# Five-sweep fused four-layer GNN kernel: paired-layer block accumulation, hand-written semaphores on all engines, resident operands, in-kernel degree sums

A Trainium2 kernel in raw Bass, reviewed for correctness before it was run.

## The reference

~~~python
import numpy as np
import jax
import jax.numpy as jnp
def _softmax(x, axis=-1):
    return jax.nn.softmax(x, axis=axis)
def _gelu(x):
    return jax.nn.gelu(x, approximate=True)
def _silu(x):
    return jax.nn.silu(x)
def _sigmoid(x):
    return jax.nn.sigmoid(x)
def _layernorm(x, axis=-1, eps=1e-05):
    m = jnp.mean(x, axis=axis, keepdims=True)
    v = jnp.var(x, axis=axis, keepdims=True)
    return (x - m) / jnp.sqrt(v + eps)
def _scatter_add(tgt, idx, src, axis=0):
    return tgt.at[idx].add(src)
def _segment_sum(src, seg, n):
    return jax.ops.segment_sum(src, seg, n)
kernel_name = 'mk_adj_preln_d4_adj_r2_058dcc'
def setup_inputs(seed: int=0):
    np.random.seed(seed)
    _w = jnp.asarray
    def _rec_inputs():
        import jax
        import jax.numpy as jnp
        _gk = jax.random.key(seed)
        x = -0.000929 + 1 * jax.random.normal(jax.random.fold_in(_gk, 1), (8192, 64), jnp.float32)
        _a = jax.random.bernoulli(jax.random.fold_in(_gk, 2), 0.00195312, (8192, 8192))
        _a = jnp.logical_or(_a, jnp.eye(8192, dtype=bool))
        _af = _a.astype(jnp.float32)
        _af = _af * jax.random.uniform(jax.random.fold_in(_gk, 3), (8192, 8192), jnp.float32, 0.05, 1)
        adj = _af
        return (x, adj)
    x, adj = _rec_inputs()
    def _L0_gnn_setup():
        import jax, jax.numpy as jnp
        import numpy as np
        HOP = 2
        N = 8192
        HIDDEN = 64
        key = jax.random.key(seed)
        k1, k2, k3 = jax.random.split(key, 3)
        user_embs = jax.random.normal(k1, (N, HIDDEN), dtype=jnp.float32)
        adj = jax.random.uniform(k2, (N, N), dtype=jnp.float32)
        limit = float(np.sqrt(6.0 / (2 * HIDDEN + HIDDEN)))
        W = jax.random.uniform(k3, (HOP, 2 * HIDDEN, HIDDEN), dtype=jnp.float32, minval=-limit, maxval=limit)
        return {'user_embs': user_embs, 'adj': adj, 'W': W}
    _L0_gnn_all = _L0_gnn_setup()
    _L0_gnn_in = {k: v for k, v in _L0_gnn_all.items() if k in ('W',)}
    del _L0_gnn_all
    def _L1_gnn_setup():
        import jax, jax.numpy as jnp
        import numpy as np
        N = 8192
        IN_F = 64
        OUT_F = 64
        key = jax.random.key(seed)
        k_x, k_adj, k_w = jax.random.split(key, 3)
        x = jax.random.normal(k_x, (N, IN_F), dtype=jnp.float32)
        adj = jax.random.uniform(k_adj, (N, N), dtype=jnp.float32)
        std = float(np.sqrt(2.0 / (IN_F + OUT_F)))
        weight = jax.random.normal(k_w, (IN_F, OUT_F), dtype=jnp.float32) * std
        bias = jnp.zeros((OUT_F,), dtype=jnp.float32)
        return {'x': x, 'adj': adj, 'weight': weight, 'bias': bias}
    _L1_gnn_all = _L1_gnn_setup()
    _L1_gnn_in = {k: v for k, v in _L1_gnn_all.items() if k in ('weight', 'bias')}
    del _L1_gnn_all
    def _L2_gnn_setup():
        import jax, jax.numpy as jnp
        import numpy as np
        P_DROP = 0.1
        key = jax.random.key(seed)
        k1, k2, k3 = jax.random.split(key, 3)
        N, D = (8192, 64)
        x = jax.random.normal(k1, (N, D), dtype=jnp.float32)
        adj = jax.random.uniform(k2, (N, N), dtype=jnp.float32)
        u = jax.random.uniform(k3, (N, D), dtype=jnp.float32)
        return {'x': x, 'adj': adj, 'u': u}
    _L2_gnn_all = _L2_gnn_setup()
    _L2_gnn_in = {k: v for k, v in _L2_gnn_all.items() if k in ('u',)}
    del _L2_gnn_all
    def _L3_gnn_setup():
        import jax, jax.numpy as jnp
        import numpy as np
        N = 8192
        F = 64
        O = 64
        key = jax.random.key(seed)
        k1, k2, k3 = jax.random.split(key, 3)
        features = jax.random.normal(k1, (N, F), dtype=jnp.float32)
        adj = jax.random.uniform(k2, (N, N), dtype=jnp.float32)
        W = jax.random.normal(k3, (O, 2 * F), dtype=jnp.float32)
        return {'features': features, 'adj': adj, 'W': W}
    _L3_gnn_all = _L3_gnn_setup()
    _L3_gnn_in = {k: v for k, v in _L3_gnn_all.items() if k in ('W',)}
    del _L3_gnn_all
    return {'x': x, 'adj': adj, 'L0_gnn_W': _L0_gnn_in['W'], 'L1_gnn_weight': _L1_gnn_in['weight'], 'L1_gnn_bias': _L1_gnn_in['bias'], 'L2_gnn_u': _L2_gnn_in['u'], 'L3_gnn_W': _L3_gnn_in['W']}
def reference(x, adj, L0_gnn_W, L1_gnn_weight, L1_gnn_bias, L2_gnn_u, L3_gnn_W):
    import jax
    import jax.numpy as jnp
    def _L0_gnn_ref(user_embs, adj, W):
        import jax, jax.numpy as jnp
        import numpy as np
        HOP = 2
        N = 8192
        HIDDEN = 64
        x = user_embs
        for k in range(HOP):
            agg = adj @ x
            x = jnp.tanh(jnp.concatenate([agg, x], axis=1) @ W[k])
        return x
    def _L1_gnn_ref(x, adj, weight, bias):
        import jax, jax.numpy as jnp
        import numpy as np
        N = 8192
        IN_F = 64
        OUT_F = 64
        support = jnp.matmul(x, weight)
        output = jnp.matmul(adj, support)
        return output + bias
    def _L2_gnn_ref(x, adj, u):
        import jax, jax.numpy as jnp
        import numpy as np
        P_DROP = 0.1
        keep = (u >= P_DROP).astype(x.dtype)
        x_drop = x * keep / (1.0 - P_DROP)
        return jnp.matmul(adj, x_drop)
    def _L3_gnn_ref(features, adj, W):
        import jax, jax.numpy as jnp
        import numpy as np
        N = 8192
        F = 64
        O = 64
        deg = jnp.sum(adj, axis=1, keepdims=True)
        neigh = adj @ features / (deg + 1.0)
        data = jnp.concatenate([features, neigh], axis=-1)
        return data @ W.T
    h = jnp.maximum(_layernorm(x, axis=-1), 0.0)
    x = x + _L0_gnn_ref(h, adj, L0_gnn_W)
    h = jnp.maximum(_layernorm(x, axis=-1), 0.0)
    x = x + _L1_gnn_ref(h, adj, L1_gnn_weight, L1_gnn_bias)
    h = jnp.maximum(_layernorm(x, axis=-1), 0.0)
    x = x + _L2_gnn_ref(h, adj, L2_gnn_u)
    h = jnp.maximum(_layernorm(x, axis=-1), 0.0)
    x = x + _L3_gnn_ref(h, adj, L3_gnn_W)
    return x
_drawn_inputs = setup_inputs
def setup_inputs(seed=0):
    import zlib
    import numpy as np
    out = dict(_drawn_inputs(seed))
    spreads = {'L1_gnn_bias': (0.0, 0.444)}
    factors = {}
    for name, (base, spread) in spreads.items():
        noise = np.random.default_rng([zlib.crc32(name.encode()), seed]).standard_normal(out[name].shape)
        drawn = base * np.exp(spread * noise) if base else spread * noise
        out[name] = jnp.asarray(drawn.astype(out[name].dtype))
    for name, factor in factors.items():
        out[name] = (out[name] * factor).astype(out[name].dtype)
    return out
~~~

## The kernel

A first version; none has passed the check yet.

The kernel runs all four pre-norm graph layers (five products with `adj`) in one launch, in fp32. It sweeps the 16×16 grid of adjacency blocks, in alternating directions for sweeps 1 to 4, with sweep 5 in the direction of sweep 4. A block whose next-layer operand already exists serves two layers at once through a 128-wide stationary operand, and the next layer's share is parked in `partial`. Degrees are summed on the Vector engine while sweep 1 streams, four diagonal blocks stay in SBUF, and the other blocks pass through an eight-slot ring. PE, ACT and the Vector engine walk one shared `SCHEDULE`, and all engines synchronise by counting semaphores.

~~~python
import concourse.bass as bass
from concourse import mybir
from contextlib import ExitStack
N = 8192
F = 64
P = 128
BLOCK = 512
NB = N // BLOCK
TPB = BLOCK // P
NT = N // P
SWEEPS = 5
GROUP = 16
NGROUPS = NT // GROUP
RING = 8
KEPT = 4
DEG_LEAD = 3
EPS = 1e-5
P_DROP = 0.1
WITH_OWN_OPERAND = (1, 2, 5)
class Row:
    def __init__(self, r):
        self.r = r
        self.sweep = r // NB + 1
        at = r % NB
        upwards = self.sweep % 2 == 0 or self.sweep == SWEEPS
        self.i = NB - 1 - at if upwards else at
        self.half = (self.sweep - 1) % 2
        i = self.i
        if self.sweep == 1:
            self.single, self.double = list(range(i, NB)), list(range(i))
        elif self.sweep == SWEEPS:
            self.single, self.double = list(range(i, -1, -1)), []
        elif self.sweep % 2 == 0:
            self.single, self.double = [i], list(range(NB - 1, i, -1))
        else:
            self.single, self.double = [i], list(range(i))
        self.own = self.sweep in WITH_OWN_OPERAND
ROWS = [Row(r) for r in range(SWEEPS * NB)]
ROW_OF = {(row.sweep, row.i): row for row in ROWS}
def partial_from_before(row):
    return row.sweep > 1 and bool(ROW_OF[row.sweep - 1, row.i].double)
def make_schedule():
    order, number = [], 0
    for row in ROWS:
        before = ROWS[row.r - 1] if row.r else None
        blocks = [(j, "single") for j in row.single] + [(j, "double") for j in row.double]
        post_at = {1: 5}.get(row.sweep, 1)
        if row.r % NB == 0 and row.sweep in (2, 3, 4):
            post_at = 0
        post_at = min(post_at, len(blocks))
        for n, (j, kind) in enumerate(blocks):
            if before and n == post_at:
                order.append(("post", before))
            order.append(("block", row, j, kind, number))
            number += 1
            if n == 0 and row.own:
                order.append(("turn", row))
            if row.sweep == 1 and row.r and n == 10:
                order.append(("degree", before))
        if before and post_at == len(blocks):
            order.append(("post", before))
        if row.r == NB:
            order.append(("degree", before))
    order.append(("post", ROWS[-1]))
    return order
SCHEDULE = make_schedule()
BLOCKS = [e for e in SCHEDULE if e[0] == "block"]
def place_blocks():
    places, in_ring, seen = [], 0, set()
    for _, row, j, _, _ in BLOCKS:
        if row.i == j and j < KEPT:
            places.append(("kept", j, j not in seen))
            seen.add(j)
        else:
            places.append(("ring", in_ring, True))
            in_ring += 1
    return places
PLACES = place_blocks()
RING_ORDER = [n for n, place in enumerate(PLACES) if place[0] == "ring"]
def is_last_single(row, j):
    return j == row.single[-1]
def used_with(row, kind):
    last = (row.single if kind == "single" else row.double)[-1]
    return 1 + next(number for _, of, j, _, number in BLOCKS if of is row and j == last)
def rows_with_doubles(r):
    return sum(bool(row.double) for row in ROWS[: r + 1])
def rows_with_own(r):
    return sum(row.own for row in ROWS[: r + 1])
def gnn_kernel(nc, adj, x, w_both, w_own, bias, u, identity, ones, out):
    f32 = mybir.dt.float32
    ALU = mybir.AluOpType
    ACT = mybir.ActivationFunctionType
    ctx = ExitStack()
    with ctx:
        def sb(name, shape):
            return ctx.enter_context(nc.sbuf_tensor(name, shape, f32))
        def bank(name):
            return ctx.enter_context(nc.psum_tensor(name, [P, BLOCK], f32))
        def sem(name):
            return ctx.enter_context(nc.semaphore(name))
        ring = sb("ring", [P, RING, TPB * BLOCK])
        kept = sb("kept", [P, KEPT, TPB * BLOCK])
        operand = sb("operand", [P, NT, 2 * F])
        partial = sb("partial", [P, NB, BLOCK])
        resid = sb("resid", [P, NT, F])
        w_both_sb = sb("w_both_sb", [P, SWEEPS, F])
        w_own_sb = sb("w_own_sb", [P, 2, F])
        bias_sb = sb("bias_sb", [P, F])
        ident = sb("ident", [P, P])
        ones_sb = sb("ones_sb", [P, 1])
        sums = sb("sums", [P, 2, BLOCK])
        own_t = sb("own_t", [P, 2, BLOCK])
        deg_part = sb("deg_part", [P, 2, 2 * BLOCK])
        deg_plus = sb("deg_plus", [P, TPB])
        rdeg = sb("rdeg", [P, NT])
        tanh_out = sb("tanh_out", [P, 2, TPB, F])
        u_in = sb("u_in", [P, 2, TPB, F])
        keep = sb("keep", [P, TPB, F])
        centred = sb("centred", [P, GROUP, F])
        stats = sb("stats", [P, GROUP, 6])
        moments = sb("moments", [P, GROUP, 2])
        sd = sb("sd", [P, GROUP])
        rsd = sb("rsd", [P, GROUP])
        eps = sb("eps", [P, 1])
        result = sb("result", [P, 2, TPB, F])
        double_acc = [bank(f"double_acc{i}") for i in range(2)]
        single_acc = [bank(f"single_acc{i}") for i in range(2)]
        natural = [bank(f"natural{i}") for i in range(2)]
        turn_acc = bank("turn_acc")
        deg_acc = bank("deg_acc")
        slot_loaded = [sem(f"slot_loaded{i}") for i in range(RING)]
        kept_loaded = [sem(f"kept_loaded{i}") for i in range(KEPT)]
        x_loaded = [sem(f"x_loaded{i}") for i in range(NGROUPS)]
        consts_loaded = sem("consts_loaded")
        u_loaded = [sem(f"u_loaded{i}") for i in range(2)]
        out_stored = [sem(f"out_stored{i}") for i in range(2)]
        eps_set = sem("eps_set")
        blocks_used = sem("blocks_used")
        turned = sem("turned")
        posted = sem("posted")
        deg_summed = sem("deg_summed")
        step = sem("step")
        deg_added = sem("deg_added")
        singles_taken = sem("singles_taken")
        sums_ready = sem("sums_ready")
        natural_taken = sem("natural_taken")
        deg_taken = sem("deg_taken")
        var_ready = sem("var_ready")
        first_ready = sem("first_ready")
        norm_ready = sem("norm_ready")
        others_taken = sem("others_taken")
        partial_saved = sem("partial_saved")
        own_ready = sem("own_ready")
        tanh_ready = sem("tanh_ready")
        sd_ready = sem("sd_ready")
        def stream_of(number):
            where, k, _ = PLACES[number]
            held = kept[:, k, :] if where == "kept" else ring[:, k % RING, :]
            return held.rearrange("p (t i) -> p t i", t=TPB)
        def wait_loaded(eng, number):
            where, k, _ = PLACES[number]
            if where == "kept":
                eng.wait_ge(kept_loaded[k], 16)
            else:
                eng.wait_ge(slot_loaded[k % RING], 16 * (k // RING + 1))
        def wait_operand(eng, sweep, j):
            if sweep == 1:
                eng.wait_ge(first_ready, j * TPB // GROUP + 1)
            elif sweep == 2:
                eng.wait_ge(tanh_ready, ROW_OF[1, j].r + 1)
            else:
                eng.wait_ge(norm_ready, ROW_OF[sweep - 1, j].r + 1 - NB)
        def tiles(i):
            return slice(i * TPB, (i + 1) * TPB)
        def half_of(half):
            return slice(half * F, (half + 1) * F)
        block = ctx.enter_context(nc.Block())
        @block.sync
        def _(sp):
            for number, (_, row, j, _, _) in enumerate(BLOCKS):
                where, k, fresh = PLACES[number]
                if where == "kept":
                    if fresh:
                        sp.dma_start(kept[:, k, :], adj[row.i, j]).then_inc(kept_loaded[k], 16)
                    continue
                if k >= RING:
                    last = RING_ORDER[k - RING]
                    sp.wait_ge(blocks_used, last + 1)
                    if last < NB * NB:
                        sp.wait_ge(deg_added, last + 1)
                sp.dma_start(ring[:, k % RING, :], adj[row.i, j]).then_inc(slot_loaded[k % RING], 16)
        @block.gpsimd
        def _(pool):
            for row in ROWS:
                if row.sweep == 4 - 1:
                    if row.r % NB >= 2:
                        pool.wait_ge(norm_ready, row.r - 2 + 1 - NB)
                    pool.dma_start(u_in[:, row.r % 2], u[:, tiles(row.i), :]).then_inc(u_loaded[row.r % 2], 16)
                if row.sweep == SWEEPS:
                    pool.wait_ge(natural_taken, row.r + 1 - 2 * NB)
                    pool.dma_start(out[:, tiles(row.i), :], result[:, row.r % 2]).then_inc(out_stored[row.r % 2], 16)
            for s in out_stored:
                pool.wait_ge(s, 16 * NB // 2)
        @block.tensor
        def _(pe):
            waited = {}
            def wait_new(semaphore, value):
                if waited.get(semaphore.name, 0) < value:
                    waited[semaphore.name] = value
                    pe.wait_ge(semaphore, value)
            class Waits:
                wait_ge = staticmethod(wait_new)
            def singles(row, j, number):
                acc = single_acc[row.r % 2]
                if j == row.single[0] and row.r >= 2:
                    wait_new(singles_taken, row.r - 1)
                    wait_new(others_taken, row.r - 1)
                stream = stream_of(number)
                for t in range(TPB):
                    column = t % 2
                    last = nc.tensor.matmul(
                        acc[half_of(column), :], operand[:, j * TPB + t, half_of(row.half)], stream[:, t, :],
                        start=j == row.single[0] and t < 2, stop=is_last_single(row, j) and t >= 2)
                return last
            def doubles(row, j, number):
                acc = double_acc[row.r % 2]
                if j == row.double[0] and row.r >= 2 and rows_with_doubles(row.r - 2):
                    wait_new(sums_ready, rows_with_doubles(row.r - 2))
                    wait_new(partial_saved, rows_with_doubles(row.r - 2))
                stream = stream_of(number)
                for t in range(TPB):
                    last = nc.tensor.matmul(
                        acc[:, :], operand[:, j * TPB + t, :], stream[:, t, :],
                        start=j == row.double[0] and t == 0, stop=j == row.double[-1] and t == TPB - 1)
                return last
            def turn(row):
                wait_operand(Waits, row.sweep, row.i)
                if rows_with_own(row.r) > 1:
                    wait_new(own_ready, rows_with_own(row.r) - 1)
                for t in range(TPB):
                    last = nc.tensor.matmul(
                        turn_acc[half_of(row.half), t * P:(t + 1) * P],
                        operand[:, row.i * TPB + t, half_of(row.half)], ident[:, :], start=True, stop=True)
                last.then_inc(turned, 1)
            def post(row):
                if row.double:
                    wait_new(sums_ready, rows_with_doubles(row.r))
                else:
                    wait_new(singles_taken, row.r + 1)
                wait_new(others_taken, row.r + 1)
                if row.own:
                    wait_new(own_ready, rows_with_own(row.r))
                if row.r >= 2:
                    before = ROWS[row.r - 2]
                    if before.sweep <= 2:
                        wait_new(tanh_ready, before.r + 1)
                    else:
                        wait_new(natural_taken, before.r + 1 - 2 * NB)
                acc = natural[row.r % 2]
                mixed = row.own and row.sweep != SWEEPS
                for t in range(TPB):
                    cut = slice(t * P, (t + 1) * P)
                    last = nc.tensor.matmul(
                        acc[:, t * F:(t + 1) * F], sums[:, row.r % 2, cut], w_both_sb[:, row.sweep - 1, :],
                        start=True, stop=not mixed)
                    if row.own:
                        to = (t + (0 if mixed else TPB)) * F
                        last = nc.tensor.matmul(
                            acc[:, to:to + F], own_t[half_of(row.half), row.r % 2, cut],
                            w_own_sb[half_of(row.half), row.sweep // SWEEPS, :], start=not mixed, stop=True)
                last.then_inc(posted, 1)
            def degree(row):
                wait_new(deg_added, (row.r + 1) * NB)
                if row.r:
                    wait_new(deg_taken, row.r)
                for t in range(TPB):
                    for s in range(2):
                        at = s * BLOCK + t * P
                        last = nc.tensor.matmul(
                            deg_acc[:, t:t + 1], deg_part[:, row.r % 2, at:at + P], ones_sb[:, :],
                            start=s == 0, stop=s == 1)
                last.then_inc(deg_summed, 1)
            wait_new(consts_loaded, 16 * 5)
            for what, row, *rest in SCHEDULE:
                if what == "block":
                    j, kind, number = rest
                    wait_operand(Waits, row.sweep, j)
                    if kind == "double":
                        wait_operand(Waits, row.sweep + 1, j)
                    wait_loaded(pe, number)
                    last = (singles if kind == "single" else doubles)(row, j, number)
                    last.then_inc(blocks_used, 1)
                elif what == "turn":
                    turn(row)
                elif what == "post":
                    post(row)
                else:
                    degree(row)
        @block.scalar
        def _(act):
            for g in range(NGROUPS):
                cut = slice(g * GROUP, (g + 1) * GROUP)
                act.dma_start(resid[:, cut, :], x[:, cut, :]).then_inc(x_loaded[g], 16)
            for to, of in ((w_both_sb, w_both), (w_own_sb, w_own), (bias_sb, bias), (ident, identity), (ones_sb, ones)):
                act.dma_start(to[:], of[:]).then_inc(consts_loaded, 16)
            deviations = [0]
            def deviation(n):
                deviations[0] += 1
                act.wait_ge(var_ready, deviations[0])
                nc.scalar.activation(sd[:, 0:n], moments[:, 0:n, 1], ACT.Sqrt, bias=eps[:, 0:1]).then_inc(sd_ready, 1)
            act.wait_ge(eps_set, 1)
            for g in range(NGROUPS):
                deviation(GROUP)
            for what, row, *rest in SCHEDULE:
                slot = row.r % 2
                if what == "block":
                    j, kind, _ = rest
                    if kind == "single" and is_last_single(row, j):
                        act.wait_ge(blocks_used, used_with(row, "single"))
                        other = half_of(1 - row.half)
                        nc.scalar.copy(sums[other, slot, :], single_acc[slot][other, :]).then_inc(others_taken, 1)
                    if kind == "double" and j == row.double[-1]:
                        act.wait_ge(blocks_used, used_with(row, "double"))
                        other = half_of(1 - row.half)
                        nc.scalar.copy(partial[other, row.i, :], double_acc[slot][other, :]).then_inc(partial_saved, 1)
                elif what == "turn":
                    act.wait_ge(turned, rows_with_own(row.r))
                    own = half_of(row.half)
                    nc.scalar.copy(own_t[own, slot, :], turn_acc[own, :]).then_inc(own_ready, 1)
                elif what == "post":
                    if row.sweep <= 2:
                        act.wait_ge(posted, row.r + 1)
                        got = natural[slot][:, 0:TPB * F].rearrange("p (t f) -> p t f", t=TPB)
                        to = operand[:, tiles(row.i), F:2 * F] if row.sweep == 1 else tanh_out[:, slot]
                        nc.scalar.activation(to, got, ACT.Tanh).then_inc(tanh_ready, 1)
                    if row.sweep in (2, 3, 4):
                        deviation(TPB)
        @block.vector
        def _(dve):
            steps = [0]
            def link(instruction):
                steps[0] += 1
                instruction.then_inc(step, 1)
                dve.wait_ge(step, steps[0])
            norms = [0]
            def normalize(values, n):
                for t in range(n):
                    last = nc.vector.bn_stats(stats[:, t, :], values[:, t, :])
                link(last)
                for t in range(n):
                    last = nc.vector.bn_aggr(moments[:, t, :], stats[:, t, :])
                last.then_inc(var_ready, 1)
                norms[0] += 1
                dve.wait_ge(sd_ready, norms[0])
                link(nc.vector.reciprocal(rsd[:, 0:n], sd[:, 0:n]))
                for t in range(n):
                    last = nc.vector.tensor_scalar(centred[:, t, :], values[:, t, :], moments[:, t, 0:1],
                                                   rsd[:, t:t + 1], ALU.subtract, ALU.mult)
                link(last)
            def first_operand(g):
                dve.wait_ge(x_loaded[g], 16)
                cut = slice(g * GROUP, (g + 1) * GROUP)
                normalize(resid[:, cut, :], GROUP)
                nc.vector.tensor_scalar_max(operand[:, cut, 0:F], centred[:, :, :], 0.0).then_inc(first_ready, 1)
            def add_degrees(number, row, j):
                acc = deg_part[:, row.r % 2, :]
                where, k, _ = PLACES[number]
                data = kept[:, k, :] if where == "kept" else ring[:, k % RING, :]
                if number % NB == 0 and row.r >= 2:
                    dve.wait_ge(deg_summed, row.r - 1)
                wait_loaded(dve, number)
                if number % NB == 0:
                    nc.vector.tensor_tensor(acc, data[:, 0:2 * BLOCK], data[:, 2 * BLOCK:], ALU.add)\
                        .then_inc(deg_added, 1)
                else:
                    link(nc.vector.tensor_tensor(acc, acc, data[:, 0:2 * BLOCK], ALU.add))
                    nc.vector.tensor_tensor(acc, acc, data[:, 2 * BLOCK:], ALU.add).then_inc(deg_added, 1)
                dve.wait_ge(deg_added, number + 1)
            def take_singles(row):
                dve.wait_ge(blocks_used, used_with(row, "single"))
                own = half_of(row.half)
                to, got = sums[own, row.r % 2, :], single_acc[row.r % 2][own, :]
                if partial_from_before(row):
                    dve.wait_ge(partial_saved, rows_with_doubles(ROW_OF[row.sweep - 1, row.i].r))
                    nc.vector.tensor_tensor(to, got, partial[own, row.i, :], ALU.add).then_inc(singles_taken, 1)
                else:
                    nc.vector.tensor_copy(to, got).then_inc(singles_taken, 1)
            def take_doubles(row):
                dve.wait_ge(blocks_used, used_with(row, "double"))
                dve.wait_ge(singles_taken, row.r + 1)
                own = half_of(row.half)
                to = sums[own, row.r % 2, :]
                nc.vector.tensor_tensor(to, double_acc[row.r % 2][own, :], to, ALU.add).then_inc(sums_ready, 1)
            def take_degrees(row):
                dve.wait_ge(deg_summed, row.r + 1)
                link(nc.vector.tensor_scalar_add(deg_plus[:, :], deg_acc[:, 0:TPB], 1.0))
                nc.vector.reciprocal(rdeg[:, tiles(row.i)], deg_plus[:, :]).then_inc(deg_taken, 1)
            def finish(row):
                slot, k = row.r % 2, row.r % NB
                got = natural[slot][:, 0:TPB * F].rearrange("p (t f) -> p t f", t=TPB)
                value = resid[:, tiles(row.i), :]
                if row.sweep == 2:
                    dve.wait_ge(tanh_ready, row.r + 1)
                    link(nc.vector.tensor_tensor(value, value, tanh_out[:, slot], ALU.add))
                if row.sweep == 3:
                    dve.wait_ge(u_loaded[slot], 16 * (k // 2 + 1))
                    dve.wait_ge(consts_loaded, 16 * 5)
                    nc.vector.tensor_scalar(keep[:, :, :], u_in[:, slot], P_DROP, 1.0 / (1.0 - P_DROP),
                                            ALU.is_ge, ALU.mult)
                    with_bias = bias_sb[:, :].unsqueeze(1).to_broadcast([P, TPB, F])
                    link(nc.vector.tensor_tensor(value, value, with_bias, ALU.add))
                if row.sweep in (3, 4):
                    dve.wait_ge(posted, row.r + 1)
                    nc.vector.tensor_tensor(value, got, value, ALU.add).then_inc(natural_taken, 1)
                    dve.wait_ge(natural_taken, row.r + 1 - 2 * NB)
                if row.sweep in (2, 4):
                    normalize(value, TPB)
                    nc.vector.tensor_scalar_max(operand[:, tiles(row.i), 0:F], centred[:, 0:TPB, :], 0.0)\
                        .then_inc(norm_ready, 1)
                if row.sweep == 3:
                    normalize(value, TPB)
                    nc.vector.scalar_tensor_tensor(operand[:, tiles(row.i), F:2 * F], centred[:, 0:TPB, :], 0.0,
                                                   keep[:, :, :], ALU.max, ALU.mult).then_inc(norm_ready, 1)
                if row.sweep == SWEEPS:
                    dve.wait_ge(posted, row.r + 1)
                    own = natural[slot][:, TPB * F:2 * TPB * F].rearrange("p (t f) -> p t f", t=TPB)
                    link(nc.vector.tensor_tensor(value, own, value, ALU.add))
                    if k >= 2:
                        dve.wait_ge(out_stored[slot], 16 * (k // 2))
                    for t in range(TPB):
                        at = row.i * TPB + t
                        last = nc.vector.scalar_tensor_tensor(result[:, slot, t], got[:, t, :], rdeg[:, at:at + 1],
                                                              value[:, t, :], ALU.mult, ALU.add)
                    last.then_inc(natural_taken, 1)
            nc.vector.memset(eps[:, :], EPS).then_inc(eps_set, 1)
            ahead = iter(e for e in BLOCKS if e[1].sweep == 1)
            def add_next_degrees():
                for _, row, j, _, number in ahead:
                    if number < NB and number * TPB % GROUP == 0:
                        first_operand(number * TPB // GROUP)
                    add_degrees(number, row, j)
                    return
            for _ in range(DEG_LEAD):
                add_next_degrees()
            for what, row, *rest in SCHEDULE:
                if what == "block":
                    add_next_degrees()
                    j, kind, _ = rest
                    if kind == "single" and is_last_single(row, j):
                        take_singles(row)
                    if kind == "double" and j == row.double[-1]:
                        take_doubles(row)
                elif what == "post":
                    if row.sweep > 1:
                        finish(row)
                elif what == "degree":
                    take_degrees(row)
def kernel(x, adj, L0_gnn_W, L1_gnn_weight, L1_gnn_bias, L2_gnn_u, L3_gnn_W):
    import numpy as np
    from concourse import bacc
    from concourse.bass_utils import run_bass_kernel_spmd
    def by_partition(a):
        return np.ascontiguousarray(np.asarray(a).reshape(NT, P, F).transpose(1, 0, 2))
    w0, w1 = np.asarray(L0_gnn_W)
    w3 = np.asarray(L3_gnn_W).T
    eye = np.eye(F, dtype=np.float32)
    both = [w0[:F], w1[:F], np.asarray(L1_gnn_weight), eye, w3[F:]]
    arrays = {
        "adj": np.ascontiguousarray(
            np.asarray(adj).reshape(NB, BLOCK, NB, TPB, P).transpose(0, 2, 4, 3, 1)
        ).reshape(NB, NB, P, TPB * BLOCK),
        "x": by_partition(x),
        "w_both": np.ascontiguousarray(np.stack([np.concatenate([w, w]) for w in both], axis=1)),
        "w_own": np.ascontiguousarray(np.stack([np.concatenate([w0[F:], w1[F:]]), np.concatenate([w3[:F], w3[:F]])], axis=1)),
        "bias": np.ascontiguousarray(np.broadcast_to(np.asarray(L1_gnn_bias), (P, F))),
        "u": by_partition(L2_gnn_u),
        "identity": np.eye(P, dtype=np.float32),
        "ones": np.ones((P, 1), np.float32),
    }
    nc = bacc.Bacc("TRN2", target_bir_lowering=False, num_devices=1)
    aps = {name: nc.dram_tensor("in_" + name, a.shape, mybir.dt.float32, kind="ExternalInput").ap()
           for name, a in arrays.items()}
    aps["out"] = nc.dram_tensor("out_rows", (P, NT, F), mybir.dt.float32, kind="ExternalOutput").ap()
    gnn_kernel(nc, **aps)
    got = run_bass_kernel_spmd(nc, [{"in_" + name: a for name, a in arrays.items()}], core_ids=[0])
    rows = got.results[0]["out_rows"]
    return np.ascontiguousarray(np.asarray(rows).transpose(1, 0, 2)).reshape(N, F)
~~~

## The check

The check is the build for the chip, then a run in the instruction-level simulator with its race detector on. The run must end, and the outputs must be finite and agree with the reference within bounds. The ways it can end:

A. it passes
B. a data race: two accesses to the same memory (SBUF, PSUM or DRAM) that nothing orders, a PSUM bank conflict among them
C. a semaphore race: a wait that different increments can meet, or an increment or clear that is not ordered with a wait and can change what the wait sees
D. deadlock or hang: instructions wait on each other for ever, whether the build finds the cycle, the simulator stops, or the run times out
E. NaN or inf turns up in an output or on the way
F. wrong values: finite, but they differ from the reference by more than the check allows
G. a read of memory that was never written or still holds another tile's data, or an access out of bounds
H. the build refuses the kernel: no space, an operand or instruction that the hardware rules do not allow, or a check of the builder such as low-precision accumulation
I. the chip stops the program with an error

## The review, before the run

**Coverage.** Sweep 2 row i adds sweep 1's `partial` (j<i), single [i] and doubles j>i. Sweeps 3 and 4 mirror this. Sweep 5 adds j>i from `partial` and singles i..0. The rows without a partial (i=0, 15, 0, 15 in sweeps 2 to 5) are those `partial_from_before` excludes. Halves alternate 0,1,0,1,0, so `other` in one sweep is `own` in the next. Host layouts and stacked weights match, including `w_own_sb[..., row.sweep // SWEEPS, :]`.

**Space.** SBUF adds up to 211,352 bytes per partition, against about 212,992 usable by the Trainium skill's SBUF page. It fits with about 1.6 KB spare. PSUM uses exactly eight banks. About 40 semaphores are used.

**Ring.** Load k waits for `blocks_used` and, in sweep 1, `deg_added` of `RING_ORDER[k - RING]`. Each slot has its own semaphore, and its previous load was waited for before reuse. At event n DVE needs block n+3, whose load needs PE past about n-5 or n-6. PE never waits for a DVE event later than its own position, so there is no cycle.

**Startup.** ACT's four initial deviations need `first_operand(3)`, which DVE reaches at event 9. By then PE has no direct wait on an ACT compute instruction, because row 0's turn has no wait for `own_ready`.

**Counts.**
- `tanh_ready` ends at 32, `norm_ready` at 48, `natural_taken` at 48, and `var_ready` and `sd_ready` at 52. The offsets `- NB` and `- 2 * NB` match.
- `deg_added` rises once per block in both branches of `add_degrees` and ends at 256.
- `out_stored` ends at 128 each, which is `16 * NB // 2`.
- `consts_loaded` is only awaited at its full 80.

**Buffer reuse.**
- `sums` and `own_t`: row r writes follow `blocks_used` or `turned` of row r, and PE issues those after `post(r-2)`.
- `single_acc` waits for both takers at r-1. `double_acc` waits for `sums_ready` and `partial_saved` at `rows_with_doubles(row.r - 2)`.
- `natural` waits for `tanh_ready` or `natural_taken` of r-2.
- `tanh_out`: PE's `post(r+2)` waits for a DVE take that follows `finish(r)`.
- `deg_part` waits for `deg_summed` at r-1. `deg_acc` waits for `deg_taken`.
- `operand`: `finish` overwrites a half only after this row's `posted`. Every sweep that read the old value has ended by then, and doubles wait for both halves.
- `u_in` waits for `norm_ready`, and `result` waits for `out_stored`.

**Same-engine DVE hazards.** Stats to moments, `rsd`, `centred`, the degree accumulator and `value` are each closed by `link` or a self-wait. `keep` is rewritten only after `take_doubles`, whose blocks had waited for the earlier `norm_ready`.

**Uninitialised reads.** Both halves of `sums` are written, by DVE (`own`) and ACT (`other`). Doubles read half 1 only after `tanh_ready` or `norm_ready`. The deviations read just the n moments written.

**Accumulation flags.** `singles` opens two groups in one bank with `start=j == row.single[0] and t < 2`, one at partitions 0–63 and one at 64–127. The skill's PSUM page says a start clears written-bits per bank and 32-partition quadrant, so t=1 does not undo t=0. In `post`, each group's second matmul directly follows its start. `degree` does the same.

**Least trust.** ACT copies `single_acc[slot][other, :]` while DVE may read `single_acc[row.r % 2][own, :]`, and `double_acc` is split the same way. Nothing orders these two reads in one bank. They touch disjoint pairs of quadrants, which the PSUM page says do not collide. A checker that looked at whole banks would object.

**Operand rules.** DVE never takes two PSUM inputs. Its SBUF inputs start in one quadrant. Row-tile matmuls use matching bases 0 or 64. N is at most 512.

**Numerics.** Everything is fp32. Variance plus eps goes through Sqrt and then a reciprocal. The dropout compare is direct, and the degree is at least the positive diagonal, plus one.

Chances: A 0.62, B 0.11, C 0.03, D 0.05, E 0.01, F 0.07, G 0.03, H 0.07, I 0.01.
Forecast: A.

## The result

The version passed the check.

## Why

No earlier try and no run with a part left out is shown. The pass settles the outcome. The reasons below come from reading the code, and each named slip is not run.

**Order of the sweeps.** The first rows of sweeps 2, 3 and 4 have one block, on the diagonal. Its operand comes from the last row of the sweep before, because the direction turns there. The line `if row.r % NB == 0 and row.sweep in (2, 3, 4): post_at = 0` puts that row's `post` ahead of the block. For row 16 the block waits for `tanh_ready` 16, which ACT gives after `posted` 16. With `post_at` 1 the block would stand first in PE's stream and the `post` after it. PE would then wait for a value that only its own later instructions can bring about, a deadlock. Sweep 5 needs no such case: row 64 starts with j=15 (`norm_ready` 33) and reaches j=0 (`norm_ready` 48) last, with `post` of row 63 after its first block.

**Two groups in one bank.** `singles` sends even t to partitions 0–63 and odd t to 64–127, with `start=j == row.single[0] and t < 2`. Each pair of quadrants gets its own start. With `t == 0` the upper half would have no start of its own, and on a chip it would, from row 2 on, add onto what an earlier row left there, giving wrong values.

**Ring slots with two readers.** PE and, in sweep 1, the Vector engine both read a ring block. SP waits for `blocks_used` at `last + 1`, and for `deg_added` at `last + 1` when `last < NB * NB`. Without the second wait a load could overwrite a block still being summed into `deg_part`.

**Startup.** The Vector engine leads by `DEG_LEAD` = 3 blocks, so the event for block 9 handles block 12 and runs `first_operand(3)`. ACT leaves its four opening deviations only once that call has raised `var_ready` to 4. PE's first direct wait on an ACT compute instruction is at the turn of row 1, after block 16, and the Vector engine's first `take_singles` is at block 15, so no cycle closes.

**Passing rows on.** `take_doubles` adds into `sums` after `dve.wait_ge(singles_taken, row.r + 1)`. `post` waits for `sums_ready` (or `singles_taken`) and for `others_taken`, so both halves of `sums` are complete. A row reuses its `sums` slot only after `blocks_used` of its own blocks, which PE issues after `post` of the row two back.

**Batches with one increment.** Many loops put `then_inc` on the last instruction only, as in `last.then_inc(natural_taken, 1)` after four writes of `result`. The rewrite of `centred` between startup groups rests on the same thing. `first_ready` is not awaited by the Vector engine itself, but `dve.wait_ge(deg_added, number + 1)` awaits a later instruction of the same engine. These hold if an engine finishes its work in order, and the detector accepted them.

**Space.** The tensors sum to 211,352 bytes per partition against about 212,800. One more 2 KiB tensor would exceed that figure.

**Not settled.** Nothing shows whether ACT's and the Vector engine's reads of one `single_acc` bank overlapped in time, or whether the detector compares by bank or by quadrant. The numerical margin and other seeds are not shown either.

## On a chip

The Trainium skill ("PSUM — Partial Sum Buffer") reports that accesses by two engines to different quadrants of one bank ran clean on trn2, which supports the split reads of `single_acc` and `double_acc`. It also reports collisions between matmuls of different row tiles into one bank and quadrant; `post` follows a 128-row matmul with a 64-row one into the same bank, a pairing that it does not list and that is not run on a chip here. How close the chip's Sqrt and Tanh come to the simulator's is not shown by any run.

## The review in hindsight

The review was right. A central step was to follow the order of `SCHEDULE` across the engines and state that "PE never waits for a DVE event later than its own position". Together with the ring distances and the startup paragraph, that covered most of the deadlock question. The count of 211,352 bytes closed the space question to within about 1,400 bytes. The place it trusted least, two engines reading different halves of one PSUM bank, went through.

There are two gaps. On hazards within the Vector engine it said `centred` and others are "closed by `link` or a self-wait". That covers reads after writes. The overwrite of `centred` by the next startup group is closed indirectly, by waits on later instructions such as that on `deg_added`, and the many increments placed on the last of a batch rest on the same in-order completion. The review named neither. It also did not spell out why `post_at = 0` is needed at the turn of sweeps 2 to 4, a spot where a slip would have hung the kernel.

## What to carry to other kernels

When several engines walk one shared schedule, check at each change of direction or phase that the step which produces an operand stands ahead of the step which waits for it in the same engine's stream. For a buffer with two readers, look for a wait on each reader before the refill. Where two accumulation groups are open in one PSUM bank, check whether they lie in different quadrants: there, as in `singles`, each gets its own start, while in one quadrant they cannot both use a start. When an increment sits on the last instruction of a batch, say explicitly that the earlier ones rest on in-order completion, and check that the issuer gives it: DMAs do not.
